# A change to a kernel

A Trainium2 kernel in raw Bass. Each change is traced through the code before it is run; then its result is given, and at the end why.

## The inputs

From the reference program:

~~~python
kernel_name = 'mk_gnn_ffn_d1_gnn_r32_d83b63'
~~~

The reference program's inputs, by name, type and shape:

~~~text
x: float32 [3125, 256]
src: int32 [53125]
dst: int32 [53125]
L0_gnn_W1: float32 [256, 256]
L0_gnn_b1: float32 [256]
L0_gnn_W2: float32 [256, 256]
L0_gnn_b2: float32 [256]
L0_gnn_W_ih: float32 [768, 256]
L0_gnn_b_ih: float32 [768]
L0_gnn_W_hh: float32 [768, 256]
L0_gnn_b_hh: float32 [768]
L0_ffn_Wg: float32 [256, 8]
L0_ffn_bg: float32 [8]
L0_ffn_bias: float32 [8]
L0_ffn_W1: float32 [8, 256, 512]
L0_ffn_b1: float32 [8, 512]
L0_ffn_W2: float32 [8, 512, 256]
L0_ffn_b2: float32 [8, 256]
~~~

## The kernel

This version passes the check below. Parts that the changes do not touch are left out, as marked.

~~~python
from contextlib import ExitStack
import concourse.bass as bass
from concourse import mybir
F32 = mybir.dt.float32
F32R = mybir.dt.float32r
F16 = mybir.dt.float16
F8 = mybir.dt.float8e4
I32 = mybir.dt.int32
U16 = mybir.dt.uint16
U32 = mybir.dt.uint32
ALU = mybir.AluOpType
ACT = mybir.ActivationFunctionType
AX = mybir.AxisListType
P = 128
N = 3125
D = 256
E = 53125
STEPS = 6
DT = D // P
NT = (N + P - 1) // P
NPAD = NT * P
TAIL = N - (NT - 1) * P
# ... lines 23 to 27 left out
WIN_COL = [t * P for t in WIN_T0]
WIN_LEN = [n * P for n in WIN_TILES]
WIN_LEN[-1] = N + N % 2 - WIN_COL[-1]
SW = 16
# ... lines 32 to 43 left out
USES = (NT + 1) // 2
USE_WIN = [max(w for w in range(NW) if WIN_T0[w] <= min(2 * u + 1, NT - 1)) for u in range(USES)]
EARLY = max(u for u in range(USES) if USE_WIN[u] < NW - 1) + 1
FILL_A = sum(USE_WIN[u] < 3 for u in range(USES))
FILL_B = sum(USE_WIN[u] < 5 for u in range(USES))
GATE_OPS = 9
# ... lines 50 to 61 stand in the diff
def gnn_ffn(nc, x, src, dst, W1, b1, W2, b2, W_ih, b_ih, W_hh, b_hh, Wg, bg, bias, F1, fb1, F2, fb2, out):
    stack = ExitStack()
    with stack:
        sems = {}
        def sem(name):
            if name not in sems:
                sems[name] = stack.enter_context(nc.semaphore(name))
            return sems[name]
        def allocator(scope):
            return lambda name, shape, dt: scope.enter_context(nc.sbuf_tensor(name, shape, dt))
# ... lines 72 to 77 stand in the diff
        gnn = ExitStack()
        gb = allocator(gnn)
        w1t = [gb(f"w1t_{p}", [P, DT, D], F32R) for p in ("hi", "lo")]
        wct = [gb(f"wct_{p}", [P, DT, G3], F32R) for p in ("hi", "lo")]
        wht = [gb(f"wht_{p}", [P, DT, G3], F32R) for p in ("hi", "lo")]
        b1_rows = gb("b1_rows", [P, D], F32R)
# ... lines 84 to 112 left out
        bb = allocator(bs)
# ... lines 114 to 121 left out
        turn_row = bb("turn_row", [P, TURN_SLOTS], F32)
        iota_key = bb("iota_key", [P, NT * SW], F16)
        iota_row = bb("iota_row", [P, P], F16)
        slice_off = bb("slice_off", [P, NSL], F32)
        hot_key = [bb(f"hot_key{s}", [P, NT * SW], F16) for s in range(2 * SLOTS)]
        hot_row = [bb(f"hot_row{s}", [P, P], F16) for s in range(2 * SLOTS)]
# ... lines 128 to 133 stand in the diff
        bnd = bb("bnd", [P, 2, 2], F32)
        small = bb("small", [P, 16], F32)
        smalli = bb("smalli", [P, 16], I32)
        b1_col = bb("b1_col", [P, DT], F32)
        b2_col = bb("b2_col", [P, DT], F32)
        bih_col = bb("bih_col", [P, GT], F32)
# ... lines 140 to 157 left out
        gate_z = ss("gate_z", [P, 512], F32)
        x_new = ss("x_new", [P, DT, 512], F32)
        steps.close()
        adj_scope.close()
# ... lines 162 to 175 stand in the diff
        expo2 = nb("expo2", [P, NT], F32)
        norm2.close()
        gate = ExitStack()
        tb = allocator(gate)
# ... lines 180 to 208 stand in the diff
        block = stack.enter_context(nc.Block())
        exact_sum = picked[:, 0, 0:NT * SW]
        exact_part = [trash[i] for i in range(2)]
        EXACT_STORED = 32 * NSL + 1
# ... lines 213 to 219 left out
        def _(sp):
# ... lines 221 to 223 left out
            for buf, inp in ((e_src, src), (e_dst, dst)):
                sp.dma_start(buf[:, 0:full // P, :], inp[0:full * P].rearrange("(g p e) -> p g e", p=P, e=P)).then_inc(sem("edges"), 16)
                sp.dma_start(buf[0:rest, full // P, :], inp[full * P:(full + rest) * P].rearrange("(p e) -> p e", e=P)).then_inc(sem("edges"), 16)
# ... lines 227 to 231 left out
            sp.dma_start(win[:], W_ih.rearrange("(t p) i -> p t i", p=P)).then_inc(inputs, 16)
            sp.dma_start(whn[:], W_hh.rearrange("(t p) i -> p t i", p=P)).then_inc(inputs, 16)
            for buf, inp in ((b1_col, b1), (b2_col, b2), (bih_col, b_ih), (bhh_col, b_hh)):
                sp.dma_start(buf[:], inp.rearrange("(t p) -> p t", p=P), allow_slow_non_contiguous=True).then_inc(inputs, 16)
# ... lines 236 to 241 stand in the diff
            sp.dma_start(bound_row[:], bound_dram.rearrange("(a p) b -> a (p b)", a=1)).then_inc(sem("bound_in"), 16)
            slow = if_slow(sp)
            with sp.If(slow > 0):
                with sp.Fori(0, NSL) as sl:
                    c0 = sp.snap(sl * SW)
# ... lines 247 to 251 left out
                def load_planes(w):
                    n, c0 = WIN_LEN[w], WIN_COL[w]
                    for i in range(2):
                        sp.dma_start(planes[:, i, :, 0:n], plane_dram[i][:, :, c0:c0 + n]).then_inc(sem("planes_in"), 16)
# ... lines 256 to 262 left out
                        load_planes((w + 1) % NW)
                for w in range(NW - 1):
                    sp.wait_ge(sem("msg_sums"), half(STEPS - 1, w, 2))
                    load_planes(w + 1)
# ... lines 267 to 327 stand in the diff
            pool.affine_select(out=ident[:], in_=ident[:], compare_op=ALU.not_equal, fill=1.0, base=0,
                               pattern=[[-1, P]], channel_multiplier=1).then_inc(sem("ident_ready"), 1)
            pool.iota(chunk_id[:], [[1, CG * P]], base=0, channel_multiplier=0, allow_small_or_imprecise_dtypes=True).then_inc(sem("iotas"), 1)
            pool.iota(slice_id[:], [[P, 2]], base=0, channel_multiplier=1, allow_small_or_imprecise_dtypes=True).then_inc(sem("iotas"), 1)
            pool.iota(iota_key[:], [[1, NT * SW]], base=0, channel_multiplier=0, allow_small_or_imprecise_dtypes=True).then_inc(sem("iotas"), 1)
            pool.iota(iota_row[:], [[1, P]], base=0, channel_multiplier=0, allow_small_or_imprecise_dtypes=True).then_inc(sem("iotas"), 1)
            pool.iota(slice_off[:], [[KEY, NSL]], base=0, channel_multiplier=0, allow_small_or_imprecise_dtypes=True).then_inc(sem("iotas"), 1)
            pool.iota(slot_id[:], [[1, SLOTS]], base=0, channel_multiplier=0, allow_small_or_imprecise_dtypes=True).then_inc(sem("iotas"), 1)
            pool.iota(part_id[:], [[P, CG]], base=0, channel_multiplier=1, allow_small_or_imprecise_dtypes=True).then_inc(sem("iotas"), 1)
            pool.memset(minus_exact[:], -float(EXACT8)).then_inc(sem("stage_free"), 2)
            pool.memset(expo[:], -0.5).then_inc(sem("p0"), 1)
            pool.wait_ge(sem("p0"), 2)
            pool.wait_ge(sem("var_ready"), 1)
            pool.tensor_tensor(rstd[:], rstd[:], expo[:], ALU.pow).then_inc(sem("rstd_ready"), 1)
            with pool.Fori(0, TURNS) as i:
                for b in range(GROUP):
                    if b % 2:
                        pool.wait_ge(sem("stage_full"), GROUP * i + (b + 5))
                        pool.tensor_copy(adj[:].bitcast(U32)[:, :, bass.ds(i * (GROUP * SW // 4) + (b - 1) * SW // 4, 2 * SW // 4)],
                                         stage[b // 2][:].bitcast(U32)).then_inc(sem("stage_free"), 1)
            slow = if_slow(pool)
            with pool.If(slow > 0):
                with pool.Fori(0, NSL) as sl:
                    pool.wait_ge(sem("exact_hi"), sl + 2)
                    pool.tensor_tensor(exact_part[1][:], exact_sum, exact_part[0][:], ALU.subtract).then_inc(sem("exact_split"), 1)
            pool.wait_ge(sem("state_lo"), NW * (STEPS + 1))
            pool.memset(x1[:, NT - 1, :], 0.0).then_inc(sem("x1_clear"), 1)
            pool.memset(expo2[:], -0.5).then_inc(sem("p0"), 1)
# ... lines 356 to 363 stand in the diff
                return [w[:, k, e, :] for w in f1w]
            return [w[:, 2 * (k - DT):2 * (k - DT) + 2, e, :] for w in f2w]
        @block.vector
        def _(dve):
            chain = [0]
            def link(ins):
                chain[0] += 1
                ins.then_inc(sem("dve_prep"), 1)
                dve.wait_ge(sem("dve_prep"), chain[0])
# ... lines 373 to 382 left out
            v.tensor_reduce(lim[:, 0, :], e_f[2][:], AX.X, ALU.min).then_inc(sem("lims"), 1)
            v.tensor_reduce(lim[:, 1, :], e_f[2][:], AX.X, ALU.max).then_inc(sem("lims"), 1)
# ... lines 385 to 396 left out
            dve.wait_ge(sem("iotas"), 7)
# ... lines 398 to 426 left out
            v.tensor_scalar(rstd[:], mv[:, :, 1], 1e-5, None, ALU.add).then_inc(sem("var_ready"), 1)
# ... lines 428 to 457 left out
            v.tensor_tensor(w1t[1][:], bank[4][:].rearrange("p (t j) -> p t j", t=DT), w1t[0][:].bitcast(F32), ALU.subtract).then_inc(sem("w_lo"), 1)
# ... lines 459 to 461 left out
            v.tensor_tensor(b1_rows[32:33, :], bank[5][32:33, 0:D], b1_rows[32:33, :].bitcast(F32), ALU.subtract).then_inc(sem("b1_done"), 1)
# ... lines 463 to 466 left out
            for j in range(4):
                t, c = j // 2, j % 2
                dve.wait_ge(sem("w_hi"), 2 + j)
                v.tensor_tensor(wht[1][:, t, c * 384:(c + 1) * 384], bank[j % 2][:, 0:384],
                                wht[0][:, t, c * 384:(c + 1) * 384].bitcast(F32), ALU.subtract).then_inc(sem("w_lo"), 1)
# ... lines 472 to 491 left out
            for u in range(USES):
                m = min(2, NT - 2 * u) * P
                dve.wait_ge(sem("xt_hi"), u + 1)
# ... lines 495 to 497 left out
                ins.then_inc(*((sem("xt_lo"), 1) if u < USES - 1 else (sem("state_lo"), NW)))
            dve.wait_ge(sem("slot_tables"), 1)
            with dve.Fori(0, TURNS) as i:
                dve.wait_ge(sem("hots_full"), GROUP * i + GROUP)
                v.tensor_copy(turn_row[:], slot_row[:].rearrange("p a b -> p (a b)")[:, bass.ds(i * TURN_SLOTS, TURN_SLOTS)])
                v.tensor_copy(turn_key[:], slot_key[:].rearrange("p a b -> p (a b)")[:, bass.ds(i * TURN_SLOTS, TURN_SLOTS)]).then_inc(sem("turn_key"), 1)
# ... lines 504 to 522 left out
            with dve.If(slow > 0):
# ... lines 524 to 526 left out
                with dve.Fori(0, NSL) as sl:
                    first = dve.value_load(bound_row[0:1, bass.ds(2 * sl, 1)], min_val=0, max_val=NCH)
                    end = dve.value_load(bound_row[0:1, bass.ds(2 * sl + 1, 1)], min_val=0, max_val=NCH)
                    with dve.Fori(first, end) as c:
                        dve.wait_ge(sem("chunk_used"), dve.snap(taken) + 1)
                        v.tensor_scalar(hot_row[0][:], iota_row[:], row_t[:, bass.ds(c, 1)], None, ALU.is_equal)
                        v.tensor_scalar(hot_key[0][:], iota_key[:], slice_off[:, bass.ds(sl, 1)], key_t[:, bass.ds(c, 1)],
                                        ALU.add, ALU.is_equal).then_inc(sem("chunk_hot"), 1)
# ... lines 535 to 555 left out
            def gates(s, w, f):
                n, c0 = WIN_LEN[w], WIN_COL[w]
# ... lines 558 to 587 left out
            def state_lo(s, w):
                n, c0 = WIN_LEN[w], WIN_COL[w]
# ... lines 590 to 594 left out
            with dve.Fori(0, STEPS) as s:
# ... lines 596 to 603 left out
                for u in range(FILL_A):
                    relu_lo(USES * s + USES + u, u)
                gates(s, NW - 1, 0)
                for u in range(FILL_A, FILL_B):
                    relu_lo(USES * s + USES + u, u)
                gates(s, NW - 1, 1)
# ... lines 610 to 616 stand in the diff
                m = min(2, NT - 2 * u)
                dve.wait_ge(sem("rows"), u + 1)
                xs = x1[:, 2 * u:2 * u + m, :].rearrange("p t d -> p (t d)")
                v.tensor_tensor(xs, xs, bank[u % 2][:, 0:m * D], ALU.add).then_inc(sem("x1_sum"), 1)
            dve.wait_ge(sem("x1_sum"), USES)
# ... lines 622 to 627 left out
            v.tensor_scalar(rstd2[:], mv2[:, :, 1], 1e-5, None, ALU.add).then_inc(sem("var_ready"), 1)
            dve.wait_ge(sem("rstd_ready"), 2)
            dve.wait_ge(sem("x1_out"), 16)
            for t in range(NT):
                v.tensor_scalar(x1[:, t, :], x1[:, t, :], mv2[:, t, 0:1], rstd2[:, t:t + 1], ALU.subtract, ALU.mult)\
                 .then_inc(sem("x1_norm"), 1)
            for u in range(USES):
                m = min(2, NT - 2 * u) * P
                dve.wait_ge(sem("x2t_hi"), u + 1)
                v.tensor_tensor(x_lo[:, :, 2 * P * u:2 * P * u + m],
                                bank[2 + u % 2][:, 0:DT * m].rearrange("p (t n) -> p t n", t=DT),
                                x_hi[:, :, 2 * P * u:2 * P * u + m].bitcast(F32), ALU.subtract).then_inc(sem("x2t_lo"), 1)
            dve.wait_ge(sem("gate_in"), 64)
            dve.wait_ge(sem("x2t_lo"), USES)
# ... lines 642 to 650 stand in the diff
            def over_experts(k):
                return top[:, k, :].rearrange("p (t a) -> p t a", a=1).broadcast_to([P, NT, NX])
            link(v.tensor_tensor(logit[:], lg, bg_b[:, 0:1, :].broadcast_to([P, NT, NX]), ALU.add))
            link(v.tensor_tensor(logit[:], logit[:], bg_b[:, 1:2, :].broadcast_to([P, NT, NX]), ALU.add))
            for k, hot_k in enumerate((hot1, hot2)):
                link(v.tensor_reduce(top[:, k, :], logit[:], AX.X, ALU.max))
                link(v.tensor_tensor(cand[:], logit[:], over_experts(k), ALU.is_equal))
                link(v.tensor_scalar(cand[:], cand[:], float(-NX), float(NX), ALU.mult, ALU.add))
                link(v.tensor_tensor(cand[:], cand[:], eid[:], ALU.add))
                link(v.tensor_reduce(top[:, 4, :], cand[:], AX.X, ALU.min))
                link(v.tensor_tensor(hot_k[:], eid[:], over_experts(4), ALU.is_equal))
                if k == 0:
# ... lines 663 to 704 stand in the diff
            act.wait_ge(sem("w_tr"), 1)
            a.activation(w1t[0][:], bank[4][:].rearrange("p (t j) -> p t j", t=DT), ACT.Copy).then_inc(sem("w_hi"), 1)
            for j in range(4):
                t, c = j // 2, j % 2
                act.wait_ge(sem("w_tr"), 7 + j)
                a.activation(wht[0][:, t, c * 384:(c + 1) * 384], bank[j % 2][:, 0:384], ACT.Copy).then_inc(sem("w_hi"), 1)
            for j in range(4):
                t, c = j // 2, j % 2
                act.wait_ge(sem("wc_scaled"), 1 + j)
                a.activation(wct[0][:, t, c * 384:(c + 1) * 384], e_f[2][:].rearrange("p g e -> p (g e)")[:, 0:384], ACT.Copy).then_inc(sem("w_hi"), 1)
            for u in range(USES):
                m = min(2, NT - 2 * u) * P
                act.wait_ge(sem("xt"), u + 1)
                a.activation(x_hi[:, :, 2 * P * u:2 * P * u + m], bank[6 + u % 2][:, 0:DT * m].rearrange("p (t n) -> p t n", t=DT),
                             ACT.Copy).then_inc(sem("xt_hi"), 1)
            with act.Fori(0, TURNS) as i:
                for b in range(GROUP):
# ... lines 722 to 726 left out
                    a.activation(stage[b // 2][:, :, (b % 2) * SW:(b % 2 + 1) * SW], bank[b][:, 0:NT * SW].rearrange("p (q c) -> p q c", c=SW),
                                 ACT.Copy, saturate=False).then_inc(sem("stage_full"), 1)
            slow = if_slow(act)
            with act.If(slow > 0):
                with act.Fori(0, NSL) as sl:
# ... lines 732 to 734 left out
                    a.activation(exact_part[0][:], bank[0][:, 0:NT * SW], ACT.Copy).then_inc(sem("exact_hi"), 1)
# ... lines 736 to 743 left out
            def msg_hi(s, w):
# ... lines 745 to 747 left out
                for f in range(DT):
                    act.wait_ge(sem("msg_sums"), half(s, w, f) + 1)
                    a.activation(m_hi[:, f, 0:n], bank[2 * (w % 2) + f][:, 0:n], ACT.Copy).then_inc(sem("msg_hi"), 1)
            def gates(s, w, f):
# ... lines 752 to 755 left out
                a.activation(gate_a[:, 0:n], gate_a[:, 0:n], ACT.Sigmoid, bias=gate_bias[:, f:f + 1]).then_inc(sem("gate_acts"), 1)
                act.wait_ge(sem("gate_ops"), theirs + 2)
                a.activation(gate_z[:, 0:n], gate_z[:, 0:n], ACT.Sigmoid, bias=gate_bias[:, 2 + f:3 + f]).then_inc(sem("gate_acts"), 1)
                act.wait_ge(sem("gate_ops"), theirs + 5)
                a.activation(gate_a[:, 0:n], gate_a[:, 0:n], ACT.Tanh, bias=gate_bias[:, 4 + f:5 + f]).then_inc(sem("gate_acts"), 1)
            def state_hi(s, w):
                n, c0 = WIN_LEN[w], WIN_COL[w]
                act.wait_ge(sem("gate_ops"), half(s, w, 2) * GATE_OPS + LEAD)
                a.activation(x_hi[:, :, c0:c0 + n], x_new[:, :, 0:n], ACT.Copy).then_inc(sem("state_hi"), 1)
# ... lines 765 to 782 left out
            for u in range(USES):
                m = min(2, NT - 2 * u) * P
                act.wait_ge(sem("x2t"), u + 1)
                a.activation(x_hi[:, :, 2 * P * u:2 * P * u + m], bank[2 + u % 2][:, 0:DT * m].rearrange("p (t n) -> p t n", t=DT),
                             ACT.Copy).then_inc(sem("x2t_hi"), 1)
            act.wait_ge(sem("top_diff"), 1)
            a.activation(top[:, 2, :], top[:, 2, :], ACT.Exp).then_inc(sem("top_exp"), 1)
            for c in range(CHUNKS):
                act.wait_ge(sem(f"chunk_in{c % 4}"), 16 * (c // 4 + 1))
                hi, lo = chunk_dst(c)
# ... lines 793 to 817 stand in the diff
            pe.wait_ge(sem("ident_ready"), 1)
            pe.wait_ge(sem("keys"), 1)
            for g in range(CG):
                for i in range(2):
                    last = nc.tensor.transpose(bank[i][:, g * P:(g + 1) * P], e_f[i][:, g, :], ident[:])
# ... lines 823 to 882 left out
            for u in range(USES):
                m = min(2, NT - 2 * u)
                pe.wait_ge(sem("x_norm"), 2 * u + m)
                if u >= 2:
                    pe.wait_ge(sem("xt_lo"), u - 1)
# ... lines 888 to 894 left out
            for name, n in (("stage_full", 4), ("hot_free", 2), ("hots_full", GROUP)):
                mm(bank[5][:, 0:2], ones_h[:], ones_h[:, 0:2], start=True, stop=True).then_inc(sem(name), n)
            with pe.Fori(0, TURNS) as i:
                for b in range(GROUP):
# ... lines 899 to 904 left out
                    mm(bank[5][:, 0:2], ones_h[:], ones_h[:, 0:2], start=True, stop=True).then_inc(sem("hot_free"), 1)
# ... lines 906 to 915 left out
            mm(bank[3][0:1, 0:1], more[:, SL_T + 1:SL_T + 2], ones_f[:, 0:1], start=True, stop=True).then_inc(sem("slow_sum"), 1)
            pe.wait_ge(sem("deg_done"), NW)
            slow = if_slow(pe)
            with pe.If(slow > 0):
                for name in ("exact_stored", "exact_hi", "chunk_used"):
                    mm(bank[5][:, 0:2], ones_h[:], ones_h[:, 0:2], start=True, stop=True).then_inc(sem(name), 1)
# ... lines 922 to 924 left out
                with pe.Fori(0, NSL) as sl:
# ... lines 926 to 929 left out
                    with pe.Fori(first, end) as c:
                        pe.wait_ge(sem("chunk_hot"), pe.snap(taken) + 1)
# ... lines 932 to 934 left out
                    mm(bank[5][:, 0:2], ones_h[:], ones_h[:, 0:2], start=True, stop=True).then_inc(sem("exact_full"), 1)
# ... lines 936 to 945 left out
            def relu_sum(t, u):
                m = min(2, NT - 2 * u)
                if not isinstance(t, int) or u >= 2:
                    pe.wait_ge(sem("relu_lo"), USES * t + max(u - 1, 0))
# ... lines 950 to 960 left out
            def messages(s, w, f, q0, q1, exact):
                n, c0 = WIN_LEN[w], WIN_COL[w]
# ... lines 963 to 972 left out
            def gates(s, w, f):
                n, c0 = WIN_LEN[w], WIN_COL[w]
# ... lines 975 to 994 left out
            def all_steps(exact):
                with pe.Fori(0, STEPS) as s:
                    for u in range(FILL_B, EARLY):
                        relu_sum(s, u)
                    pe.wait_ge(sem("relu_lo"), USES * s + EARLY)
# ... lines 1000 to 1004 left out
                    pe.wait_ge(sem("relu_lo"), USES * s + USES)
# ... lines 1006 to 1024 left out
            pe.wait_ge(sem("ident_r"), 1)
            pe.wait_ge(sem("relu_lo"), USES * STEPS + FILL_B)
# ... lines 1027 to 1037 left out
            for u in range(USES):
                m = min(2, NT - 2 * u)
                pe.wait_ge(sem("x1_norm"), 2 * u + m)
                if u >= 2:
                    pe.wait_ge(sem("x2t_lo"), u - 1)
                for t in range(DT):
                    for k in range(m):
                        last = nc.tensor.transpose(bank[2 + u % 2][:, (t * m + k) * P:(t * m + k + 1) * P],
                                                   x1[:, 2 * u + k, t * P:(t + 1) * P], ident[:])
                last.then_inc(sem("x2t"), 1)
# ... lines 1048 to 1111 stand in the diff
    import numpy as _np
    import concourse.bacc as _bacc
    from concourse.bass_utils import run_bass_kernel_spmd as _run
    nc = _bacc.Bacc("TRN2", target_bir_lowering=False, num_devices=1)
# ... lines 1116 to 1124 left out
~~~

## The check

Each version is built for the chip and then run in the instruction-level simulator with its race detector on. The run must end, and the outputs must be finite and agree with the reference within bounds. A version can fail by a data race, a semaphore race, a deadlock, NaN or inf, wrong values, a read of memory that it has not written, or a refusal by the build. The simulator fills memory that was never written with NaN and refuses most reads of bytes that still belong to an earlier tile. The race detector takes semaphore waits and drains, with what follows from them, as order. Queue order serves between TensorE's matmuls and transposes, except in the row-tile case below; on another engine it does not order a compute instruction's write after an earlier compute instruction's read, whatever the distance. It also counts as data races, when nothing orders them, two engines on one PSUM bank and 32-partition quadrant, reads included; two matmuls from different row tiles of one tiling mode into one bank and quadrant; and two Pool instructions in which different Q7 cores both read or both write the same 16 partitions, the cores being counted from each operand's start partition. A wait on an engine's compute instruction covers its earlier compute instructions. Most reads of SBUF or PSUM bytes last written under another tensor's name are refused, padding included.

## Change 1, to the kernel above

~~~diff
--- before.py
+++ after.py
@@ -50,12 +50,11 @@
 NX = 8
 HID = 512
 HT = HID // P
-FW = 448
-FN = (N + FW - 1) // FW
-PIECES = 4
-FP = FW // PIECES
-FLAST = N - (FN - 1) * FW - (PIECES - 1) * FP
-COMB_BANK = (0, 1, 2, 3, 6, 7, 5)
+TILE = 512
+TT = TILE // P
+MAX_TILES = (2 * N + NX * (TILE - 1)) // TILE
+SLOT_ROWS = (MAX_TILES + 1) * TILE
+OUT_TILES = 5
 BLOCKS = NX * HT
 CHUNKS = 2 * DT * NX
 LEAD = 6
@@ -72,6 +71,26 @@
         sb = allocator(stack)
         bank = [stack.enter_context(nc.psum_tensor(f"bank{i}", [P, 512], F32)) for i in range(8)]
         ident = sb("ident", [P, P], F32)
+        tile_scope = ExitStack()
+        ab = allocator(tile_scope)
+        raw_scope = ExitStack()
+        raw = [allocator(raw_scope)(f"raw{i}", [P, HID], F32) for i in range(4)]
+        raw_scope.close()
+        h_hi = ab("h_hi", [P, HT, TILE], F32R)
+        h_lo = ab("h_lo", [P, HT, TILE], F32R)
+        act_h = [ab(f"act_h{i}", [P, TILE], F32) for i in range(2)]
+        slot_x = ab("slot_x", [P, TT, D], F32)
+        slot_y = ab("slot_y", [P, TT, D], F32)
+        xt_hi = ab("xt_hi", [P, DT, TILE], F32R)
+        xt_lo = ab("xt_lo", [P, DT, TILE], F32R)
+        out_bias = ab("out_bias", [P, NX, D], F32)
+        eid = ab("eid", [P, NT, NX], F32)
+        logit = ab("logit", [P, NT, NX], F32)
+        cand = ab("cand", [P, NT, NX], F32)
+        hot1 = ab("hot1", [P, NT, NX], F32)
+        hot2 = ab("hot2", [P, NT, NX], F32)
+        chosen = ab("chosen", [P, NT, NX], F16)
+        tile_scope.close()
         x_hi = sb("x_hi", [P, DT, NPAD], F32R)
         x_lo = sb("x_lo", [P, DT, NPAD], F32R)
         slow_flag = sb("slow_flag", [1, 1], I32)
@@ -128,6 +147,7 @@
         stage = [bb(f"stage{i}", [P, NT, 2 * SW], F8) for i in range(2)]
         trash = [bb(f"trash{i}", [P, NT * SW], F16) for i in range(GROUP)]
         over = bb("over", [P, NSL], F32)
+        zero_rows = bb("zero_rows", [P, D], F32)
         bound_row = bb("bound_row", [1, 2 * 2 * P], I32)
         bound = bb("bound", [P, 2, 2], I32)
         slice_id = bb("slice_id", [P, 2], F32)
@@ -162,14 +182,19 @@
         gnn.close()
         ffn = ExitStack()
         fb = allocator(ffn)
+        final = ExitStack()
+        y_pair = allocator(final)("y_pair", [P, NT, 2, D], F32)
+        final.close()
         f1w = [fb(f"f1w_{p}", [P, DT, NX, HID], F32R) for p in ("hi", "lo")]
         f2w = [fb(f"f2w_{p}", [P, HT, NX, D], F32R) for p in ("hi", "lo")]
-        ident_r = fb("ident_r", [P, P], F32R)
+        x1 = fb("x1", [P, NT, D], F32)
         hid_bias = fb("hid_bias", [P, BLOCKS], F32)
-        out_bias = fb("out_bias", [NX, D], F32)
+        top = fb("top", [P, 6, NT], F32)
+        slot_of = fb("slot_of", [P, 2, NT], U32)
+        tiles_of = fb("tiles_of", [P, NX + 1], I32)
         norm2 = ExitStack()
         nb = allocator(norm2)
-        x1 = nb("x1", [P, NT, D], F32)
+        ident_r = nb("ident_r", [P, P], F32R)
         st2 = nb("st2", [P, NT, 6], F32)
         mv2 = nb("mv2", [P, NT, 2], F32)
         rstd2 = nb("rstd2", [P, NT], F32)
@@ -180,29 +205,17 @@
         wg = tb("wg", [P, DT, NX], F32)
         wg_r = [tb(f"wg_{p}", [P, DT, NX], F32R) for p in ("hi", "lo")]
         bg_b = tb("bg_b", [P, 2, NX], F32)
-        eid = tb("eid", [P, NT, NX], F32)
-        logit = tb("logit", [P, NT, NX], F32)
-        cand = tb("cand", [P, NT, NX], F32)
-        hot1 = tb("hot1", [P, NT, NX], F32)
-        hot2 = tb("hot2", [P, NT, NX], F32)
-        top = tb("top", [P, 6, NT], F32)
-        comb_t = tb("comb_t", [NX, NPAD], F32)
         hid_bias_rows = tb("hid_bias_rows", [BLOCKS, P], F32)
-        raw = [tb(f"raw{i}", [P, HID], F32) for i in range(4)]
+        all_ones = tb("all_ones", [P, P], F16)
+        before = tb("before", [P, P], F16)
+        valid = tb("valid", [P, 1], F32)
+        room = tb("room", [P, 2, NX], F32)
+        roomi = tb("roomi", [P, NX], I32)
         gate.close()
-        hb_ = ExitStack()
-        hb = allocator(hb_)
-        act_h = [hb(f"act_h{i}", [P, FW], F32) for i in range(2)]
-        h_hi = [hb(f"h_hi{i}", [P, FW], F32R) for i in range(2)]
-        h_lo = [hb(f"h_lo{i}", [P, FW], F32R) for i in range(2)]
-        comb_b = [hb(f"comb_b{i}", [P, FW], F32) for i in range(4)]
-        comb_w = hb("comb_w", [NX, FW], F32)
-        y_t = hb("y_t", [P, DT, FW], F32)
-        y_rows = hb("y_rows", [FP, PIECES, D], F32)
-        hb_.close()
         ffn.close()
         x1_dram = nc.dram_tensor("x1_scratch", (NPAD, D), F32, kind="Internal").ap()
-        comb_dram = nc.dram_tensor("comb_scratch", (NX, NPAD), F32, kind="Internal").ap()
+        slot_in = nc.dram_tensor("slot_in", (SLOT_ROWS, D), F32, kind="Internal").ap()
+        slot_out = nc.dram_tensor("slot_out", (SLOT_ROWS, D), F32, kind="Internal").ap()
         plane_dram = [nc.dram_tensor(f"plane_scratch{i}", (P, NT, ACOLS), F16, kind="Internal").ap() for i in range(2)]
         bound_dram = nc.dram_tensor("bound_scratch", (2 * P, 2), I32, kind="Internal").ap()
         inputs = sem("inputs")
@@ -236,6 +249,10 @@
             sp.wait_ge(sem("xa_clear"), 1)
             sp.dma_start(xa[:, 0:NT - 1, :], x[0:(NT - 1) * P, :].rearrange("(t p) d -> p t d", p=P)).then_inc(sem("x_in"), 16)
             sp.dma_start(xa[0:TAIL, NT - 1, :], x[(NT - 1) * P:N, :]).then_inc(sem("x_in"), 16)
+            sp.wait_ge(sem("zero_rows"), 1)
+            for buf in (slot_in, slot_out):
+                sp.dma_start(buf.rearrange("(t p) d -> p t d", p=P),
+                             zero_rows[:].rearrange("p (a d) -> p a d", a=1).broadcast_to([P, SLOT_ROWS // P, D])).then_inc(sem("slots_zero"), 16)
             sp.wait_ge(sem("bound_col"), 1)
             sp.dma_start(bound_dram.rearrange("(t p) b -> p t b", p=P), bound[:]).then_inc(sem("bound_out"), 16)
             sp.wait_ge(sem("bound_out"), 16)
@@ -267,61 +284,55 @@
             sp.wait_ge(sem("x1_clear"), 1)
             sp.dma_start(x1[:, 0:NT - 1, :], x[0:(NT - 1) * P, :].rearrange("(t p) d -> p t d", p=P)).then_inc(sem("x_again"), 16)
             sp.dma_start(x1[0:TAIL, NT - 1, :], x[(NT - 1) * P:N, :]).then_inc(sem("x_again"), 16)
-            sp.dma_start(out_bias[:], fb2[:]).then_inc(sem("out_bias_in"), 16)
             sp.wait_ge(sem("x1_sum"), USES)
             sp.dma_start(x1_dram.rearrange("(t p) d -> p t d", p=P), x1[:]).then_inc(sem("x1_out"), 16)
-            sp.wait_ge(sem("x2t"), USES)
+            sp.wait_ge(sem("x1_norm"), NT)
             sp.dma_start(wg[:], Wg.rearrange("(t p) e -> p t e", p=P)).then_inc(sem("gate_in"), 16)
             sp.dma_start(bg_b[:, 0, :], bg.rearrange("(a e) -> a e", a=1).broadcast_to([P, NX])).then_inc(sem("gate_in"), 16)
             sp.dma_start(bg_b[:, 1, :], bias.rearrange("(a e) -> a e", a=1).broadcast_to([P, NX])).then_inc(sem("gate_in"), 16)
             sp.dma_start(hid_bias_rows[:], fb1.rearrange("e (t p) -> (e t) p", p=P)).then_inc(sem("gate_in"), 16)
+            sp.wait_ge(sem("logits"), 1)
+            for e in range(NX):
+                sp.dma_start(out_bias[:, e, :], fb2[e:e + 1, :].broadcast_to([P, D])).then_inc(sem("out_bias_in"), 16)
             for c in range(CHUNKS):
                 e, k = c // 4, c % 4
                 if c >= 4:
                     sp.wait_ge(sem("chunk_lo"), c - 3)
-                if c == CHUNKS // 2:
-                    sp.wait_ge(sem("comb_sb"), 1)
-                    sp.dma_start(comb_dram[:], comb_t[:]).then_inc(sem("comb_out"), 16)
                 if k < DT:
                     sp.dma_start(raw[c % 4][:], F1[e, k * P:(k + 1) * P, :]).then_inc(sem(f"chunk_in{c % 4}"), 16)
                 else:
                     h0 = (k - DT) * 2 * P
                     sp.dma_start(raw[c % 4][:].rearrange("p (t d) -> p t d", t=2),
                                  F2[e, h0:h0 + 2 * P, :].rearrange("(t p) d -> p t d", p=P)).then_inc(sem(f"chunk_in{c % 4}"), 16)
-            sp.wait_ge(sem("chunk_lo"), CHUNKS)
-            sp.wait_ge(sem("comb_out"), 16)
-            def load_comb(e, c0):
-                sp.dma_start(comb_b[e % 4][:], comb_dram[e:e + 1, bass.ds(c0, FW)].broadcast_to([P, FW]))\
-                  .then_inc(sem(f"comb_in{e % 4}"), 16)
-            for e in range(4):
-                load_comb(e, 0)
-            def load_rows(w):
-                sp.dma_start(comb_w[:], comb_dram[:, bass.ds(w * FW, FW)]).then_inc(sem("comb_w_in"), 16)
-                sp.dma_start(y_rows[:], x1_dram[bass.ds(w * FW, FW), :].rearrange("(j p) d -> p j d", p=FP)).then_inc(sem("x1_in"), 16)
-            def feed(w, experts):
-                for e in experts:
-                    sp.wait_ge(sem("h_scaled"), BLOCKS * w + HT * (e + 1))
-                    n = e + 4
-                    load_comb(n % NX, (w + n // NX) * FW)
-                sp.wait_ge(sem("y_ready"), (PIECES // 2) * (w + 1))
-            load_rows(0)
-            with sp.Fori(0, FN - 1) as w:
-                feed(w, range(NX))
-                sp.dma_start(out[bass.ds(w * FW, FW), :].rearrange("(j p) d -> p j d", p=FP), y_rows[:]).then_inc(sem("y_stored"), 16)
-                sp.wait_ge(sem("y_stored"), 16 * (w + 1))
-                load_rows(w + 1)
-            feed(FN - 1, range(NX - 4))
-            r0 = (FN - 1) * FW
-            r1 = r0 + (PIECES - 1) * FP
-            sp.dma_start(out[r0:r1, :].rearrange("(j p) d -> p j d", p=FP), y_rows[:, 0:PIECES - 1, :]).then_inc(sem("y_stored"), 16)
-            sp.dma_start(out[r1:N, :], y_rows[0:FLAST, PIECES - 1, :]).then_inc(sem("y_stored"), 16)
-            sp.wait_ge(sem("y_stored"), 16 * (FN + 1))
+            sp.wait_ge(sem("scattered"), 16 * 2 * NT)
+            def load_tile(r0):
+                sp.dma_start(slot_x[:], slot_in[bass.ds(r0, TILE), :].rearrange("(j p) d -> p j d", p=P)).then_inc(sem("tile_in"), 16)
+            load_tile(0)
+            sp.dma_start(x1[:], x1_dram.rearrange("(t p) d -> p t d", p=P)).then_inc(sem("x1_in"), 16)
+            tiles = sp.value_load(tiles_of[0:1, NX:NX + 1], min_val=0, max_val=MAX_TILES)
+            with sp.Fori(0, tiles) as t:
+                r0 = sp.snap(t * TILE)
+                r1 = sp.snap(t * TILE + TILE)
+                sp.wait_ge(sem("tile_turned"), t + 1)
+                load_tile(r1)
+                sp.wait_ge(sem("y_ready"), 2 * t + 4)
+                sp.dma_start(slot_out[bass.ds(r0, TILE), :].rearrange("(j p) d -> p j d", p=P), slot_y[:]).then_inc(sem("y_stored"), 16)
+            for g in range(NT // OUT_TILES):
+                t0, t1 = g * OUT_TILES, (g + 1) * OUT_TILES
+                sp.wait_ge(sem("summed"), t1)
+                if t1 < NT:
+                    sp.dma_start(out[t0 * P:t1 * P, :].rearrange("(t p) d -> p t d", p=P), x1[:, t0:t1, :]).then_inc(sem("stored"), 16)
+                else:
+                    sp.dma_start(out[t0 * P:(t1 - 1) * P, :].rearrange("(t p) d -> p t d", p=P), x1[:, t0:t1 - 1, :]).then_inc(sem("stored"), 16)
+                    sp.dma_start(out[(t1 - 1) * P:N, :], x1[0:TAIL, t1 - 1, :]).then_inc(sem("stored"), 16)
+            sp.wait_ge(sem("stored"), 16 * (NT // OUT_TILES + 1))
         INPUTS = 16 * 8
         @block.gpsimd
         def _(pool):
             pool.memset(ones_f[:], 1.0).then_inc(sem("ones_ready"), 1)
             pool.memset(e_src[:], -1).then_inc(sem("edges_clear"), 1)
             pool.memset(e_dst[:], 0).then_inc(sem("edges_clear"), 1)
+            pool.memset(zero_rows[:], 0.0).then_inc(sem("zero_rows"), 1)
             pool.memset(xa[:, NT - 1, :], 0.0).then_inc(sem("xa_clear"), 1)
             pool.memset(ident[:], 0.0).then_inc(sem("p0"), 1)
             pool.wait_ge(sem("p0"), 1)
@@ -356,8 +367,32 @@
             pool.wait_ge(sem("p0"), 3)
             pool.wait_ge(sem("var_ready"), 2)
             pool.tensor_tensor(rstd2[:], rstd2[:], expo2[:], ALU.pow).then_inc(sem("rstd_ready"), 1)
-            pool.wait_ge(sem("x2t"), USES)
+            pool.wait_ge(sem("logits"), 1)
             pool.iota(eid[:], [[0, NT], [1, NX]], base=0, channel_multiplier=0, allow_small_or_imprecise_dtypes=True).then_inc(sem("iotas"), 1)
+            pool.memset(before[:], 1.0)
+            pool.memset(all_ones[:], 1.0)
+            pool.memset(valid[:], 1.0).then_inc(sem("p0"), 1)
+            pool.wait_ge(sem("p0"), 4)
+            pool.affine_select(out=before[:], in_=before[:], compare_op=ALU.is_gt, fill=0.0, base=0,
+                               pattern=[[1, P]], channel_multiplier=-1).then_inc(sem("iotas"), 1)
+            pool.affine_select(out=valid[:], in_=valid[:], compare_op=ALU.is_gt, fill=0.0, base=TAIL,
+                               pattern=[[0, 1]], channel_multiplier=-1).then_inc(sem("iotas"), 1)
+            pool.wait_ge(sem("slots_zero"), 32)
+            pool.wait_ge(sem("slot_of"), 1)
+            for t in range(NT):
+                n = TAIL if t == NT - 1 else P
+                for k in range(2):
+                    pool.indirect_dma_start(slot_in[:], bass.IndirectOffsetOnAxis(ap=slot_of[0:n, k, t:t + 1], axis=0),
+                                            x1[0:n, t, :], None).then_inc(sem("scattered"), 16)
+            tiles = pool.value_load(tiles_of[0:1, NX:NX + 1], min_val=0, max_val=MAX_TILES)
+            pool.wait_ge(sem("y_stored"), tiles * 16 + 1)
+            pool.memset(valid[:], 0.0).then_inc(sem("experts_done"), 1)
+            pool.wait_ge(sem("experts_done"), 1)
+            for t in range(NT):
+                n = TAIL if t == NT - 1 else P
+                for k in range(2):
+                    pool.indirect_dma_start(y_pair[0:n, t, k, :], None, slot_out[:],
+                                            bass.IndirectOffsetOnAxis(ap=slot_of[0:n, k, t:t + 1], axis=0)).then_inc(sem(f"gathered{t % 4}"), 16)
         def chunk_dst(c):
             e, k = c // 4, c % 4
             if k < DT:
@@ -610,7 +645,6 @@
                 state_lo(s, NW - 1)
             dve.wait_ge(sem("state_lo"), NW * (STEPS + 1))
             dve.wait_ge(sem("relu_lo"), USES * STEPS + FILL_B)
-            link(v.tensor_copy(ident_r[:], ident[:]))
             v.tensor_copy(ident_r[:], ident[:]).then_inc(sem("ident_r"), 1)
             dve.wait_ge(sem("x_again"), 32)
             for u in range(USES):
@@ -642,9 +676,9 @@
             link(v.tensor_copy(wg_r[0][:], wg[:]))
             v.tensor_tensor(wg_r[1][:], wg[:], wg_r[0][:].bitcast(F32), ALU.subtract).then_inc(sem("wg_split"), 1)
             dve.wait_ge(sem("hid_bias_t"), 1)
-            link(v.tensor_copy(hid_bias[:], bank[5][:, 0:BLOCKS]))
+            v.tensor_copy(hid_bias[:], bank[5][:, 0:BLOCKS]).then_inc(sem("hid_bias_sb"), 1)
             dve.wait_ge(sem("logits"), 1)
-            dve.wait_ge(sem("iotas"), 8)
+            dve.wait_ge(sem("iotas"), 10)
             lg = bank[4][:, 0:NT * NX].rearrange("p (t e) -> p t e", e=NX)
             def over_tiles(row):
                 return row[:].rearrange("p (a e) -> p a e", a=1).broadcast_to([P, NT, NX])
@@ -663,42 +697,72 @@
                     link(v.tensor_scalar(cand[:], hot_k[:], -3.0e38, None, ALU.mult))
                     link(v.tensor_tensor(logit[:], logit[:], cand[:], ALU.add))
             v.tensor_tensor(top[:, 2, :], top[:, 1, :], top[:, 0, :], ALU.subtract).then_inc(sem("top_diff"), 1)
+            link(v.tensor_scalar(hot1[:, NT - 1, :], hot1[:, NT - 1, :], valid[:, 0:1], None, ALU.mult))
+            link(v.tensor_scalar(hot2[:, NT - 1, :], hot2[:, NT - 1, :], valid[:, 0:1], None, ALU.mult))
+            v.tensor_tensor(chosen[:], hot1[:], hot2[:], ALU.add).then_inc(sem("chosen"), 1)
             dve.wait_ge(sem("top_exp"), 1)
             link(v.tensor_scalar(top[:, 3, :], top[:, 2, :], 1.0, None, ALU.add))
             link(v.reciprocal(top[:, 4, :], top[:, 3, :]))
             link(v.tensor_tensor(top[:, 5, :], top[:, 2, :], top[:, 4, :], ALU.mult))
-            link(v.tensor_tensor(hot1[:], hot1[:], over_experts(4), ALU.mult))
-            link(v.tensor_tensor(hot2[:], hot2[:], over_experts(5), ALU.mult))
-            v.tensor_tensor(hot1[:], hot1[:], hot2[:], ALU.add).then_inc(sem("combine"), 1)
+            dve.wait_ge(sem("earlier"), 1)
+            per = bank[6][:, 0:2 * NT * NX].rearrange("p (i t e) -> p i t e", i=2, e=NX)
+            link(v.memset(cand[:, 0, :], 0.0))
+            for t in range(1, NT):
+                link(v.tensor_tensor(cand[:, t, :], cand[:, t - 1, :], per[:, 1, t - 1, :], ALU.add))
+            link(v.tensor_tensor(room[:, 0, :], cand[:, NT - 1, :], per[:, 1, NT - 1, :], ALU.add))
+            link(v.tensor_scalar(room[:, 0, :], room[:, 0, :], float(TILE - 1), None, ALU.add))
+            link(v.tensor_copy(roomi[:], room[:, 0, :]))
+            link(v.tensor_scalar(tiles_of[:, 0:NX], roomi[:], TILE.bit_length() - 1, None, ALU.arith_shift_right))
+            link(v.tensor_copy(room[:, 0, :], tiles_of[:, 0:NX]))
+            link(v.tensor_reduce(room[:, 1, NX - 1:NX], room[:, 0, :], AX.X, ALU.add))
+            v.tensor_copy(tiles_of[:, NX:NX + 1], room[:, 1, NX - 1:NX]).then_inc(sem("tiles_of"), 1)
+            link(v.memset(room[:, 1, 0:1], 0.0))
+            for e in range(1, NX):
+                link(v.scalar_tensor_tensor(room[:, 1, e:e + 1], room[:, 0, e - 1:e], float(TILE), room[:, 1, e - 1:e], ALU.mult, ALU.add))
+            link(v.tensor_tensor(cand[:], cand[:], per[:, 0], ALU.add))
+            link(v.tensor_tensor(cand[:], cand[:], room[:, 1:2, :].broadcast_to([P, NT, NX]), ALU.add))
+            for k, hot_k in enumerate((hot1, hot2)):
+                link(v.tensor_tensor(logit[:], hot_k[:], cand[:], ALU.mult))
+                link(v.tensor_reduce(top[:, k, :], logit[:], AX.X, ALU.add))
+            v.tensor_copy(slot_of[:], top[:, 0:2, :]).then_inc(sem("slot_of"), 1)
             for c in range(CHUNKS):
                 dve.wait_ge(sem("chunk_hi"), c + 1)
                 hi, lo = chunk_dst(c)
                 src_ = raw[c % 4][:] if c % 4 < DT else raw[c % 4][:].rearrange("p (t d) -> p t d", t=2)
                 v.tensor_tensor(lo, src_, hi.bitcast(F32), ALU.subtract).then_inc(sem("chunk_lo"), 1)
-                if c == 3:
-                    dve.wait_ge(sem("comb_tr"), (NT + 3) // 4)
-                    for g in range((NT + 3) // 4):
-                        n = min(4, NT - 4 * g) * P
-                        c0 = 0 if g < 6 else P
-                        last = v.tensor_copy(comb_t[:, g * 512:g * 512 + n], bank[COMB_BANK[g]][0:NX, c0:c0 + n])
-                    last.then_inc(sem("comb_sb"), 1)
+            def split_tile(turn):
+                dve.wait_ge(sem("xt_hi2"), turn)
+                for f in range(DT):
+                    v.tensor_tensor(xt_lo[:, f, :], bank[4 + f][:], xt_hi[:, f, :].bitcast(F32), ALU.subtract).then_inc(sem("xt_split"), 1)
             dve.wait_ge(sem("chunk_lo"), CHUNKS)
-            dve.wait_ge(sem("comb_out"), 16)
-            with dve.Fori(0, FN) as w:
-                for i in range(BLOCKS):
-                    n = BLOCKS * w + i
-                    b, e = i % 2, i // HT
-                    if i % HT == 0:
-                        dve.wait_ge(sem(f"comb_in{e % 4}"), 32 * w + 16 * (e // 4 + 1))
-                    dve.wait_ge(sem("h_relu"), n + 1)
-                    v.tensor_tensor(act_h[b][:], act_h[b][:], comb_b[e % 4][:], ALU.mult).then_inc(sem("h_scaled"), 1)
-                    dve.wait_ge(sem("h_hi"), n + 1)
-                    v.tensor_tensor(h_lo[b][:], act_h[b][:], h_hi[b][:].bitcast(F32), ALU.subtract).then_inc(sem("h_lo"), 1)
-                dve.wait_ge(sem("x1_in"), 16 * (w + 1))
-                for j in range(PIECES // 2):
-                    dve.wait_ge(sem("y_turned"), (PIECES // 2) * w + j + 1)
-                    ys = y_rows[:, 2 * j:2 * j + 2, :].rearrange("p t d -> p (t d)")
-                    v.tensor_tensor(ys, ys, bank[6 + j][0:FP, :], ALU.add).then_inc(sem("y_ready"), 1)
+            dve.wait_ge(sem("out_bias_in"), 16 * NX)
+            split_tile(1)
+            done = dve.alloc_register("dve_tiles")
+            dve.reg_mov(done, 0)
+            for e in range(NX):
+                tiles = dve.value_load(tiles_of[0:1, e:e + 1], min_val=0, max_val=MAX_TILES)
+                with dve.Fori(0, tiles):
+                    n = dve.snap(done)
+                    for h in range(HT):
+                        i = e * HT + h
+                        dve.wait_ge(sem("h_hi"), HT * n + (h + 1))
+                        v.tensor_scalar(act_h[h % 2][:], bank[h][:], hid_bias[:, i:i + 1], 0.0, ALU.add, ALU.max).then_inc(sem("h_relu"), 1)
+                        dve.wait_ge(sem("h_relu"), HT * n + (h + 1))
+                        v.tensor_tensor(h_lo[:, h, :], act_h[h % 2][:], h_hi[:, h, :].bitcast(F32), ALU.subtract).then_inc(sem("h_lo"), 1)
+                    split_tile(n + 2)
+                    dve.wait_ge(sem("y_stored"), 16 * n + 1)
+                    for j in range(2):
+                        dve.wait_ge(sem("y_sums"), 2 * n + (j + 3))
+                        v.tensor_tensor(slot_y[:, 2 * j:2 * j + 2, :], bank[6 + j][:].rearrange("p (t d) -> p t d", t=2),
+                                        out_bias[:, e:e + 1, :].broadcast_to([P, 2, D]), ALU.add).then_inc(sem("y_ready"), 1)
+                    dve.reg_add(done, done, 1)
+            dve.wait_ge(sem("x1_in"), 16)
+            for t in range(NT):
+                m = TAIL if t == NT - 1 else P
+                dve.wait_ge(sem(f"gathered{t % 4}"), 32 * (t // 4 + 1))
+                v.scalar_tensor_tensor(x1[0:m, t, :], y_pair[0:m, t, 0, :], top[0:m, 4, t:t + 1], x1[0:m, t, :], ALU.mult, ALU.add).then_inc(sem("first_summed"), 1)
+                dve.wait_ge(sem("first_summed"), t + 1)
+                v.scalar_tensor_tensor(x1[0:m, t, :], y_pair[0:m, t, 1, :], top[0:m, 5, t:t + 1], x1[0:m, t, :], ALU.mult, ALU.add).then_inc(sem("summed"), 1)
         @block.scalar
         def _(act):
             a = nc.scalar
@@ -793,25 +857,26 @@
                 src_ = raw[c % 4][:] if c % 4 < DT else raw[c % 4][:].rearrange("p (t d) -> p t d", t=2)
                 a.activation(hi, src_, ACT.Copy).then_inc(sem("chunk_hi"), 1)
             act.wait_ge(sem("chunk_lo"), CHUNKS)
-            act.wait_ge(sem("comb_out"), 16)
-            with act.Fori(0, FN) as w:
-                for i in range(BLOCKS + 1):
-                    n = BLOCKS * w + i
-                    if i < BLOCKS:
-                        act.wait_ge(sem("h_sums"), n + 1)
-                        if i >= 2:
-                            act.wait_ge(sem("h_lo"), BLOCKS * w + (i - 1))
-                        a.activation(act_h[i % 2][:], bank[i % 4][:, 0:FW], ACT.Relu, bias=hid_bias[:, i:i + 1]).then_inc(sem("h_relu"), 1)
-                    if i >= 1:
-                        b = (i - 1) % 2
-                        act.wait_ge(sem("h_scaled"), n)
-                        if i >= 3:
-                            act.wait_ge(sem("y_sums"), BLOCKS * w + (i - 2))
-                        a.activation(h_hi[b][:], act_h[b][:], ACT.Copy).then_inc(sem("h_hi"), 1)
-                act.wait_ge(sem("y_full"), w + 1)
+            def tile_hi(turn):
+                act.wait_ge(sem("tile_turned"), turn)
                 for f in range(DT):
-                    last = a.activation(y_t[:, f, :], bank[4 + f][:, 0:FW], ACT.Copy)
-                last.then_inc(sem("y_t"), 1)
+                    last = a.activation(xt_hi[:, f, :], bank[4 + f][:], ACT.Copy)
+                last.then_inc(sem("xt_hi2"), 1)
+            tile_hi(1)
+            act.wait_ge(sem("tiles_of"), 1)
+            done = act.alloc_register("act_tiles")
+            act.reg_mov(done, 0)
+            for e in range(NX):
+                tiles = act.value_load(tiles_of[0:1, e:e + 1], min_val=0, max_val=MAX_TILES)
+                with act.Fori(0, tiles):
+                    n = act.snap(done)
+                    act.wait_ge(sem("y_sums"), 2 * n + 2)
+                    for h in range(HT):
+                        i = e * HT + h
+                        act.wait_ge(sem("h_sums"), HT * n + (h + 1))
+                        a.activation(h_hi[:, h, :], bank[h][:], ACT.Relu, bias=hid_bias[:, i:i + 1]).then_inc(sem("h_hi"), 1)
+                    tile_hi(n + 2)
+                    act.reg_add(done, done, 1)
         @block.tensor
         def _(pe):
             mm = nc.tensor.matmul
@@ -1048,64 +1113,56 @@
             pe.wait_ge(sem("x2t_lo"), USES)
             pe.wait_ge(sem("wg_split"), 1)
             nc.tensor.transpose(bank[5][:, 0:BLOCKS], hid_bias_rows[:], ident[0:BLOCKS, 0:BLOCKS]).then_inc(sem("hid_bias_t"), 1)
-            first_mm = True
             for t in range(NT):
                 for k in range(DT):
                     for xs in (x_hi, x_lo):
                         for ws in wg_r:
                             last = mm(bank[4][:, t * NX:(t + 1) * NX], xs[:, k, t * P:(t + 1) * P], ws[:, k, :],
-                                      start=first_mm, stop=True, skip_group_check=True)
-                            first_mm = False
+                                      start=t == 0 and k == 0 and xs is x_hi and ws is wg_r[0], stop=True, skip_group_check=True)
             last.then_inc(sem("logits"), 1)
-            pe.wait_ge(sem("combine"), 1)
-            for g in range((NT + 3) // 4):
-                o = bank[COMB_BANK[g]]
-                for k in range(min(4, NT - 4 * g)):
-                    c = k if g < 6 else 1
-                    last = nc.tensor.transpose(o[0:NX, c * P:(c + 1) * P], hot1[:, 4 * g + k, :], ident[:])
-                last.then_inc(sem("comb_tr"), 1)
-            pe.wait_ge(sem("comb_sb"), 1)
-            pe.wait_ge(sem("out_bias_in"), 16)
-            with pe.Fori(0, FN) as w:
-                c0 = pe.snap(w * FW)
-                for i in range(BLOCKS + 2):
-                    if i < BLOCKS:
-                        e, h = i // HT, i % HT
-                        if h == 0:
-                            pe.wait_ge(sem("chunk_lo"), 4 * e + DT)
-                        if i >= 4:
-                            pe.wait_ge(sem("h_relu"), BLOCKS * w + (i - 3))
+            pe.wait_ge(sem("chosen"), 1)
+            sel = chosen[:].rearrange("p t e -> p (t e)")
+            mm(bank[6][:, 0:NT * NX], before[:], sel, start=True, stop=True, skip_group_check=True)
+            mm(bank[6][:, NT * NX:2 * NT * NX], all_ones[:], sel, start=False, stop=True, skip_group_check=True).then_inc(sem("earlier"), 1)
+            def turn_tile(turn):
+                pe.wait_ge(sem("tile_in"), 16 * turn)
+                for f in range(DT):
+                    for j in range(TT):
+                        last = nc.tensor.transpose(bank[4 + f][:, j * P:(j + 1) * P], slot_x[:, j, f * P:(f + 1) * P], ident[:])
+                last.then_inc(sem("tile_turned"), 1)
+            pe.wait_ge(sem("hid_bias_sb"), 1)
+            pe.wait_ge(sem("slot_of"), 1)
+            for name, n in (("h_lo", HT), ("y_sums", 2), ("y_ready", 2), ("y_stored", 1)):
+                mm(bank[5][:, 0:2], all_ones[:], before[:, 0:2], start=True, stop=True).then_inc(sem(name), n)
+            turn_tile(1)
+            done = pe.alloc_register("pe_tiles")
+            pe.reg_mov(done, 0)
+            pe.wait_ge(sem("chunk_lo"), CHUNKS)
+            for e in range(NX):
+                tiles = pe.value_load(tiles_of[0:1, e:e + 1], min_val=0, max_val=MAX_TILES)
+                with pe.Fori(0, tiles):
+                    n = pe.snap(done)
+                    pe.wait_ge(sem("xt_split"), 2 * n + 2)
+                    for h in range(HT):
+                        pe.wait_ge(sem("h_lo"), HT * n + (h + 1))
                         k = 0
                         for t in range(DT):
-                            for xs, ws in ((x_hi, f1w[0]), (x_lo, f1w[0]), (x_hi, f1w[1])):
-                                last = mm(bank[i % 4][:, 0:FW], ws[:, t, e, h * P:(h + 1) * P], xs[:, t, bass.ds(c0, FW)],
-                                          start=k == 0, stop=k == 5)
+                            for xs, ws in ((xt_hi, f1w[0]), (xt_lo, f1w[0]), (xt_hi, f1w[1])):
+                                last = mm(bank[h][:], ws[:, t, e, h * P:(h + 1) * P], xs[:, t, :], start=k == 0, stop=k == 5)
                                 k += 1
                         last.then_inc(sem("h_sums"), 1)
-                    if i >= 2:
-                        j = i - 2
-                        e, h = j // HT, j % HT
-                        if h == 0:
-                            pe.wait_ge(sem("chunk_lo"), 4 * e + 4)
-                        pe.wait_ge(sem("h_lo"), BLOCKS * w + j + 1)
-                        for f in range(DT):
-                            k = 0
-                            for hs, ws in ((h_hi, f2w[0]), (h_lo, f2w[0]), (h_hi, f2w[1])):
-                                last = mm(bank[4 + f][:, 0:FW], ws[:, h, e, f * P:(f + 1) * P], hs[j % 2][:],
-                                          start=j == 0 and k == 0, stop=False)
-                                k += 1
-                        last.then_inc(sem("y_sums"), 1)
-                pe.wait_ge(sem("comb_w_in"), 16 * (w + 1))
-                for f in range(DT):
-                    last = mm(bank[4 + f][:, 0:FW], out_bias[:, f * P:(f + 1) * P], comb_w[:], start=False, stop=True)
-                last.then_inc(sem("y_full"), 1)
-                pe.wait_ge(sem("y_t"), w + 1)
-                for j in range(PIECES):
-                    for f in range(DT):
-                        last = nc.tensor.transpose(bank[6 + j // 2][0:FP, (j % 2) * D + f * P:(j % 2) * D + (f + 1) * P],
-                                                   y_t[:, f, j * FP:(j + 1) * FP], ident[:])
-                    if j % 2:
-                        last.then_inc(sem("y_turned"), 1)
+                    turn_tile(n + 2)
+                    pe.wait_ge(sem("y_ready"), 2 * n + 2)
+                    for j in range(TT):
+                        for h in range(HT):
+                            if j == 0:
+                                pe.wait_ge(sem("h_lo"), HT * n + (HT + h + 1))
+                            for k, (hs, ws) in enumerate(((h_hi, f2w[0]), (h_lo, f2w[0]), (h_hi, f2w[1]))):
+                                last = mm(bank[6 + j // 2][:, (j % 2) * D:(j % 2 + 1) * D], hs[:, h, j * P:(j + 1) * P], ws[:, h, e, :],
+                                          start=j % 2 == 0 and h == 0 and k == 0, stop=True, skip_group_check=True)
+                        if j % 2:
+                            last.then_inc(sem("y_sums"), 1)
+                    pe.reg_add(done, done, 1)
 _INS = ["x", "src", "dst"] + ["L0_gnn_" + n for n in ("W1", "b1", "W2", "b2", "W_ih", "b_ih", "W_hh", "b_hh")] \
     + ["L0_ffn_" + n for n in ("Wg", "bg", "bias", "W1", "b1", "W2", "b2")]
 def kernel(**inputs):
~~~

### Trace

1. Diff, in order.
 - Constants: TILE=512, TT=4, MAX_TILES=(6250+4088)//512=20, SLOT_ROWS=21*512=10752, OUT_TILES=5.
 - `tile_scope`: raw, h_hi, h_lo, act_h, slot_x, slot_y, xt_hi, xt_lo, out_bias, eid, logit, cand, hot1, hot2, chosen, all placed under x_hi/x_lo.
 - `zero_rows` [P,256] F32 in `bb`.
 - ffn scope: `y_pair` over f1w; x1, top, slot_of and tiles_of kept; ident_r moved; gate buffers added.
 - DRAM slot_in and slot_out.
 - SP: zero fill on `slots_zero`, out_bias, chunks, tile loop, stores.
 - Pool: memset, masks, scatter, gather.
 - DVE: one ident_r copy removed; slot arithmetic, tile loop, final sums.
 - ACT: h_hi and tile_hi.
 - PE: counting matmuls, seeds, tile loop.

2. Does the scope fit under x_hi/x_lo? Those take 2*25600=51200 bytes. The scope takes 8192+8192+4096+4096+4096+4096+4096+8192+5*800+... The first seven entries give 36864, out_bias brings 45056, five 800-byte tables 49056, chosen 49456. It fits. x_hi and x_lo are last read by the logits matmuls. SP and Pool wait `logits` 1 before out_bias, raw and eid; DVE waits it before cand. raw (8192 bytes) shares bytes with h_hi only, and ACT waits `chunk_lo` CHUNKS before writing h_hi. Closed.

3. SBUF total. Base: 512+51200+32=51744. f1w 65536, f2w 65536 and x1 25600 give 208416. With padding, hid_bias 128, top 608, slot_of 224 and tiles_of 64 give 209440. ident_r 512, st2 608, mv2 224, rstd2 128 and expo2 128 give 211040. The usable space is about 208 KiB. The gate group takes about 1408 bytes and ends near 210848. It fits. The gate group lies over ident_r, st2, mv2 and rstd2; SP waits `x1_norm` NT before wg, and Pool waits `logits` before its masks.

4. Slot arithmetic. `before[p,j]` is 1 for j>p, so the matmul counts earlier rows of one tile; `all_ones` gives tile totals. The second matmul has start=False on other columns of bank 6, whose bits the first cleared, so it overwrites. valid zeroes rows 53..127 of tile 24. Counts plus 511, shifted by 9, give tiles, and their sum is at most 20. Offsets add 512 times the preceding tiles. Links order the chain; room[:,1,7] is copied to tiles_of before later linked writes. Weights are 1/(1+x) and x/(1+x), with the unweighted bias inside slot_y. Values agree.

5. Tile loop, n=0. Seeds: h_lo 4, y_sums 2, y_ready 2, y_stored 1. PE waits h_lo 1..4, met by the seed; ACT waits y_sums 2 and h_sums 1; DVE waits h_hi 1 before reading bank 0, so ACT and DVE do not share a bank. The second matmuls wait h_lo 5..8. DVE waits y_sums 3 and 4, raising y_ready to 4; SP waits 2*0+4. At n=1 PE waits h_lo 5, y_ready 4, and DVE waits y_stored 17. At n=19 DVE waits y_stored 305 and SP y_ready 42. The extra load at tiles*512 ends by row 10752. No cycle appears.

6. Does DVE overwrite act_h[0] at h=2 before its own h=0 read ends? The wait on h_relu after h=1 is for an instruction issued behind that read, so it covers it. The write of h_lo follows h_hi, which follows y_sums 2n+2, so PE has finished the previous tile. Closed.

7. y_pair takes 51200 bytes inside f1w hi/lo. Pool waits `tiles * 16 + 1` on y_stored, and every stored tile follows its matmuls. Rows past TAIL are neither gathered nor read. x1 is reloaded after `scattered` 1600, and x1_dram is complete through x1_out and x1_norm.

8. Gather semaphores. Pool issues 50 gathers with no wait between them; tiles 0,4,8,... all raise `gathered0`. DVE waits 32 for tile 0. Can tile 4 supply part of that 32? Nothing keeps it back. The Trainium skill's page "DMA: Bandwidth & Descriptors" says two DMAs in flight on one semaphore let an intermediate wait pass early, since each of 16 engines adds its own 1. Four semaphores over 25 tiles do not remove that. A fault stands here, late in the program: y_pair may be read before it lands, on a wait that different increments can meet.

9. zero_rows. Writer: Pool memset, `zero_rows` 1. Readers: two SP DMAs,
 `sp.dma_start(buf.rearrange(...), zero_rows[:]...broadcast_to([P, SLOT_ROWS // P, D])).then_inc(sem("slots_zero"), 16)`.
 Each writes 10752*1024 bytes, about 11 MB, so they stay in flight for tens of microseconds. Who waits for them before zero_rows' bytes are reused? `slots_zero` is a new name, so unchanged omitted lines cannot wait on it. Its only wait is `pool.wait_ge(sem("slots_zero"), 32)`, after the logits, just before the scatter.

10. Are the bytes reused before then? zero_rows is in the build scope `bb`, with stage, trash and hot_key. Every scope above slow_flag starts at or above 51744, and the ffn scope later covers 51744..211040, leaving under 2 KiB of room. Within that range x1 is cleared by Pool and loaded by SP after `state_lo`, and ACT writes f1w and f2w after `chunk_in`; neither chain includes slots_zero. The step buffers probably come first, although the lines that place them are left out. Whichever buffer takes those bytes, its writer has no wait on the zero DMAs.

11. Could a later SP DMA cover them? SP goes on to wait bound_out 16. The same skill page says completion is not FIFO per issuing engine, and a later DMA reaching 16 says nothing of an earlier one. The wait on bound_out therefore orders nothing for zero_rows. The write after read remains unordered, unless zero_rows sits in the narrow strip above the ffn scope, which is unlikely for a buffer placed mid-scope.

12. Removed DVE link copy: the surviving ident_r copy raises `ident_r`, which PE waits for; out_bias has its own wait of 128 before use. Both are sound.

13. Weighing. The arithmetic, counters and space hold. Two ordering faults remain. The zero_rows reuse is met first, around the step or expert buffers, and holds whatever the timing; the gather semaphore comes at the end. The forecast is a data race on the bytes of zero_rows, with the semaphore race as the next candidate. The doubt is whether the detector counts one DMA queue as ordered, which would close both.

Verdict before the run: it fails with a data race (chance of passing: 24 in 100).

### Result

The version failed with a semaphore race.

~~~text
SemaphoreRace: DVE (I-2964) waits for semaphore $149 gathered0 >= 32, which can be met by Pool (I-587) (incremented it to 16), Pool (I-590) (incremented it to 32) and also by Pool (I-611) (incremented it to 48), Pool (I-614) (incremented it to 64): on hardware the wait may pass after either.
~~~

## Trying a fix

Step 8 found it: on $149 gathered0, DVE's 32 can be met by tile 0's I-587 and I-590 or with tile 4's I-611 and I-614. Pool must await a slot before reusing it. Steps 9 to 11's likely zero_rows reuse gets `slots_zero` waits on each writer too.

~~~diff
--- before.py
+++ after.py
@@ -254,4 +254,5 @@
                 sp.dma_start(buf.rearrange("(t p) d -> p t d", p=P),
                              zero_rows[:].rearrange("p (a d) -> p a d", a=1).broadcast_to([P, SLOT_ROWS // P, D])).then_inc(sem("slots_zero"), 16)
+            sp.wait_ge(sem("slots_zero"), 32)
             sp.wait_ge(sem("bound_col"), 1)
             sp.dma_start(bound_dram.rearrange("(t p) b -> p t b", p=P), bound[:]).then_inc(sem("bound_out"), 16)
@@ -351,4 +352,5 @@
             pool.wait_ge(sem("var_ready"), 1)
             pool.tensor_tensor(rstd[:], rstd[:], expo[:], ALU.pow).then_inc(sem("rstd_ready"), 1)
+            pool.wait_ge(sem("slots_zero"), 32)
             with pool.Fori(0, TURNS) as i:
                 for b in range(GROUP):
@@ -391,4 +393,6 @@
             for t in range(NT):
                 n = TAIL if t == NT - 1 else P
+                if t >= 4:
+                    pool.wait_ge(sem(f"gathered{t % 4}"), 32 * (t // 4))
                 for k in range(2):
                     pool.indirect_dma_start(y_pair[0:n, t, k, :], None, slot_out[:],
@@ -533,4 +537,5 @@
                 ins.then_inc(*((sem("xt_lo"), 1) if u < USES - 1 else (sem("state_lo"), NW)))
             dve.wait_ge(sem("slot_tables"), 1)
+            dve.wait_ge(sem("slots_zero"), 32)
             with dve.Fori(0, TURNS) as i:
                 dve.wait_ge(sem("hots_full"), GROUP * i + GROUP)
@@ -782,4 +787,5 @@
                 a.activation(x_hi[:, :, 2 * P * u:2 * P * u + m], bank[6 + u % 2][:, 0:DT * m].rearrange("p (t n) -> p t n", t=DT),
                              ACT.Copy).then_inc(sem("xt_hi"), 1)
+            act.wait_ge(sem("slots_zero"), 32)
             with act.Fori(0, TURNS) as i:
                 for b in range(GROUP):
~~~

Before tile t, Pool awaits 32 * (t // 4) on its semaphore, exactly the earlier total, so every uncounted increment follows the counted ones. The `slots_zero` waits count both zero fills, which need only an early Pool memset, so no cycle forms, and each engine that could reuse zero_rows is ordered behind them. No space is added. The remaining risk is a fault in the final sums or values that the stopped run never showed. Chance of passing: 82 in 100.

The patched version passed the check.

The run confirms the gather repair with all hunks together; it was not run on a chip. That wait cures the fault and gives up gathers beyond four tiles in flight. Whether the four `slots_zero` waits were needed is unproven: they rest on left-out lines and may only add order. "Pool must await a slot" is too strong: one semaphore per tile, or a DVE wait for each name's full total, would also do. The zero fills do not "need only an early Pool memset": SP also waits `xa_clear`.

## Why change 1 failed

A wait for a count of DMA increments is safe from an increment that it did not count only if that increment is ordered after the wait or after the increments that it counted. Tile 4's gathers were ordered after neither. The Trainium skill's page "DMA: Bandwidth & Descriptors" gives the mechanism: separate +1 writes from engines that finish independently. Before the change, `load_comb` reused a `comb_in` name only after `h_scaled`, hence after DVE's wait. By that page a chip would be harmed too: the first `scalar_tensor_tensor` could read `y_pair` rows not yet landed. Not run on a chip.

The trace in hindsight. Step 8 found the reported fault with the right rule, but step 13 ranked it second and forecast a data race. What misled it is step 10: "Whichever buffer takes those bytes, its writer has no wait on the zero DMAs." Neither the address of `zero_rows` nor the writer that reuses its bytes had been established, yet step 13 said that the race "holds whatever the timing". The failing run reported no such race, and the patched version adds `slots_zero` waits, so its pass does not show whether they were needed.

Step 11 also claims too much when it says that the wait on `bound_out` "orders nothing". The skill page's counterexample is a later DMA on a single engine, whereas both sides of the `bound_out` DMA have 128 as their slowest dimension, which gives 16 engines. The page also says that each engine's increment lands only after that engine's earlier writes.

Step 8 needed no unseen line: the loop, the counting wait and the shared name are all printed, which should have put it first.

Step 13's doubt, that the detector might count one DMA queue as ordered, is answered for the gathers by the message, which rejects them although one Pool queue issues them. Step 7 gives `scattered` as 1600; `16 * 2 * NT` is 800.

To carry over. When a change issues many DMAs without waits onto a few rotating semaphores, check for each wait that every increment which it does not count is ordered after the wait or after the increments that it counts; with neither, the wait does not prove that the counted DMAs have finished. Rank such a fully printed fault above an overlap whose addresses have not been worked out.
